# First-graph bias build moved to VectorE, and the final layernorm affine of phase B rescheduled and shared between GpSimd and VectorE

A Trainium2 kernel in raw Bass, reviewed for correctness before it was run.

## The reference

~~~python
import numpy as np
import jax
import jax.numpy as jnp
def _softmax(x, axis=-1):
    return jax.nn.softmax(x, axis=axis)
def _gelu(x):
    return jax.nn.gelu(x, approximate=True)
def _silu(x):
    return jax.nn.silu(x)
def _sigmoid(x):
    return jax.nn.sigmoid(x)
def _layernorm(x, axis=-1, eps=1e-05):
    m = jnp.mean(x, axis=axis, keepdims=True)
    v = jnp.var(x, axis=axis, keepdims=True)
    return (x - m) / jnp.sqrt(v + eps)
def _scatter_add(tgt, idx, src, axis=0):
    return tgt.at[idx].add(src)
def _segment_sum(src, seg, n):
    return jax.ops.segment_sum(src, seg, n)
kernel_name = 'mk_adj_resnorm_d2_adj_r2_5be5c9'
def setup_inputs(seed: int=0):
    np.random.seed(seed)
    _w = jnp.asarray
    def _rec_inputs():
        import jax
        import jax.numpy as jnp
        _gk = jax.random.key(seed)
        x = -0.0001538 + 1 * jax.random.normal(jax.random.fold_in(_gk, 1), (16, 512, 384), jnp.float32)
        _w = (1.0 + jnp.arange(512, dtype=jnp.float32)) ** (-0.5)
        _w = _w / _w.mean()
        _pij = jnp.clip(0.00390625 * _w[:, None] * _w[None, :], 0.0, 1.0)
        _a = jax.random.uniform(jax.random.fold_in(_gk, 2), (16, 512, 512)) < _pij
        _af = _a.astype(jnp.float32)
        _af = _af * jax.random.uniform(jax.random.fold_in(_gk, 3), (16, 512, 512), jnp.float32, 0.05, 0.999992)
        adj = _af
        return (x, adj)
    x, adj = _rec_inputs()
    def _L0_gnn_setup():
        import jax, jax.numpy as jnp
        import numpy as np
        B, N, D, H = (8, 512, 384, 12)
        HD = D // H
        def _split_heads(x):
            b, n, _ = x.shape
            return x.reshape(b, n, H, HD).transpose(0, 2, 1, 3)
        key = jax.random.key(seed)
        ks = jax.random.split(key, 10)
        input_graph = jax.random.normal(ks[0], (B, N, D), dtype=jnp.float32)
        u = jax.random.uniform(ks[1], (B, N, N), dtype=jnp.float32)
        keep = jax.random.uniform(ks[2], (B, N, N)) < 0.15
        adj = jnp.where(keep, u, 0.0)
        s = 1.0 / np.sqrt(D)
        Wq = jax.random.normal(ks[3], (D, D), dtype=jnp.float32) * s
        bq = jnp.zeros((D,), dtype=jnp.float32)
        Wk = jax.random.normal(ks[4], (D, D), dtype=jnp.float32) * s
        bk = jnp.zeros((D,), dtype=jnp.float32)
        Wv = jax.random.normal(ks[5], (D, D), dtype=jnp.float32) * s
        bv = jnp.zeros((D,), dtype=jnp.float32)
        beta = jnp.asarray(0.1, dtype=jnp.float32)
        return {'input_graph': input_graph, 'adj': adj, 'Wq': Wq, 'bq': bq, 'Wk': Wk, 'bk': bk, 'Wv': Wv, 'bv': bv, 'beta': beta}
    _L0_gnn_all = _L0_gnn_setup()
    _L0_gnn_in = {k: v for k, v in _L0_gnn_all.items() if k in ('Wq', 'bq', 'Wk', 'bk', 'Wv', 'bv', 'beta')}
    del _L0_gnn_all
    def _L1_gnn_setup():
        import jax, jax.numpy as jnp
        import numpy as np
        B, S, H, L = (32, 256, 384, 2)
        def _layer_norm(z, a, b, eps=0.001):
            mu = jnp.mean(z, axis=-1, keepdims=True)
            sigma = jnp.std(z, axis=-1, keepdims=True, ddof=1)
            return (z - mu) / (sigma + eps) * a + b
        key = jax.random.key(seed)
        ks = jax.random.split(key, 6)
        hidden_state = jax.random.normal(ks[0], (B, S, H), dtype=jnp.float32)
        adjacency_matrix = (jax.random.uniform(ks[1], (B, S, S)) < 0.2).astype(jnp.float32)
        W_left = 0.05 * jax.random.normal(ks[2], (L, H, H), dtype=jnp.float32)
        W_right = 0.05 * jax.random.normal(ks[3], (L, H, H), dtype=jnp.float32)
        W_lin = 0.05 * jax.random.normal(ks[4], (L, H, H), dtype=jnp.float32)
        b_lin = jnp.zeros((L, H), dtype=jnp.float32)
        ln_a = jnp.ones((L, H), dtype=jnp.float32)
        ln_b = jnp.zeros((L, H), dtype=jnp.float32)
        return {'hidden_state': hidden_state, 'adjacency_matrix': adjacency_matrix, 'W_left': W_left, 'W_right': W_right, 'W_lin': W_lin, 'b_lin': b_lin, 'ln_a': ln_a, 'ln_b': ln_b}
    _L1_gnn_all = _L1_gnn_setup()
    _L1_gnn_in = {k: v for k, v in _L1_gnn_all.items() if k in ('W_left', 'W_right', 'W_lin', 'b_lin', 'ln_a', 'ln_b')}
    del _L1_gnn_all
    return {'x': x, 'adj': adj, 'L0_gnn_Wq': _L0_gnn_in['Wq'], 'L0_gnn_bq': _L0_gnn_in['bq'], 'L0_gnn_Wk': _L0_gnn_in['Wk'], 'L0_gnn_bk': _L0_gnn_in['bk'], 'L0_gnn_Wv': _L0_gnn_in['Wv'], 'L0_gnn_bv': _L0_gnn_in['bv'], 'L0_gnn_beta': _L0_gnn_in['beta'], 'L1_gnn_W_left': _L1_gnn_in['W_left'], 'L1_gnn_W_right': _L1_gnn_in['W_right'], 'L1_gnn_W_lin': _L1_gnn_in['W_lin'], 'L1_gnn_b_lin': _L1_gnn_in['b_lin'], 'L1_gnn_ln_a': _L1_gnn_in['ln_a'], 'L1_gnn_ln_b': _L1_gnn_in['ln_b']}
def reference(x, adj, L0_gnn_Wq, L0_gnn_bq, L0_gnn_Wk, L0_gnn_bk, L0_gnn_Wv, L0_gnn_bv, L0_gnn_beta, L1_gnn_W_left, L1_gnn_W_right, L1_gnn_W_lin, L1_gnn_b_lin, L1_gnn_ln_a, L1_gnn_ln_b):
    import jax
    import jax.numpy as jnp
    def _L0_gnn_ref(input_graph, adj, Wq, bq, Wk, bk, Wv, bv, beta):
        import jax, jax.numpy as jnp
        import numpy as np
        B, N, D, H = (8, 512, 384, 12)
        HD = D // H
        def _split_heads(x):
            b, n, _ = x.shape
            return x.reshape(b, n, H, HD).transpose(0, 2, 1, 3)
        q = _split_heads(input_graph @ Wq + bq)
        k = _split_heads(input_graph @ Wk + bk)
        v = _split_heads(input_graph @ Wv + bv)
        scores = jnp.einsum('bhqd,bhkd->bhqk', q, k) / jnp.sqrt(jnp.asarray(HD, input_graph.dtype))
        adj_e = adj[:, None, :, :]
        scores = scores + beta * adj_e
        scores = jnp.where(adj_e > 0, scores, jnp.asarray(-9000000000000000.0, scores.dtype))
        probs = jax.nn.softmax(scores, axis=-1)
        out = jnp.einsum('bhqk,bhkd->bhqd', probs, v)
        return out.transpose(0, 2, 1, 3).reshape(input_graph.shape[0], input_graph.shape[1], D)
    def _L1_gnn_ref(hidden_state, adjacency_matrix, W_left, W_right, W_lin, b_lin, ln_a, ln_b):
        import jax, jax.numpy as jnp
        import numpy as np
        B, S, H, L = (32, 256, 384, 2)
        def _layer_norm(z, a, b, eps=0.001):
            mu = jnp.mean(z, axis=-1, keepdims=True)
            sigma = jnp.std(z, axis=-1, keepdims=True, ddof=1)
            return (z - mu) / (sigma + eps) * a + b
        temper = float(np.sqrt(H))
        adj = adjacency_matrix
        adj_tri = jnp.triu(adj, k=1)
        diag_mask = jnp.triu(adj, k=0) - adj_tri
        h = hidden_state
        for l in range(L):
            m_left = jnp.einsum('bsh,oh->bso', h, W_left[l])
            m_right = jnp.einsum('bsh,oh->bso', h, W_right[l])
            u_left = jnp.einsum('bih,bjh->bij', h, m_left) / temper
            u_right = jnp.einsum('bih,bjh->bij', h, m_right) / temper
            u = u_left * adj_tri + u_left * diag_mask + u_right * jnp.swapaxes(adj_tri, 1, 2)
            delta_exp_u = jnp.exp(u) * adj
            attention = delta_exp_u / (jnp.sum(delta_exp_u, axis=2, keepdims=True) + 1e-10)
            h_lin = jnp.einsum('bsh,oh->bso', h, W_lin[l]) + b_lin[l]
            ctx = jnp.matmul(attention, h_lin)
            h = jax.nn.relu(_layer_norm(ctx, ln_a[l], ln_b[l]))
        return h
    x = _layernorm(x + _L0_gnn_ref(x, adj, L0_gnn_Wq, L0_gnn_bq, L0_gnn_Wk, L0_gnn_bk, L0_gnn_Wv, L0_gnn_bv, L0_gnn_beta), axis=-1)
    x = _layernorm(x + _L1_gnn_ref(x, adj, L1_gnn_W_left, L1_gnn_W_right, L1_gnn_W_lin, L1_gnn_b_lin, L1_gnn_ln_a, L1_gnn_ln_b), axis=-1)
    return x
_drawn_inputs = setup_inputs
def setup_inputs(seed=0):
    import zlib
    import numpy as np
    out = dict(_drawn_inputs(seed))
    spreads = {'L0_gnn_bq': (0.0, 0.337),
     'L0_gnn_bk': (0.0, 0.8),
     'L0_gnn_bv': (0.0, 0.1),
     'L1_gnn_b_lin': (0.0, 0.1),
     'L1_gnn_ln_a': (1.0, 0.2),
     'L1_gnn_ln_b': (0.0, 0.1)}
    factors = {'L1_gnn_W_right': 4.871}
    for name, (base, spread) in spreads.items():
        noise = np.random.default_rng([zlib.crc32(name.encode()), seed]).standard_normal(out[name].shape)
        drawn = base * np.exp(spread * noise) if base else spread * noise
        out[name] = jnp.asarray(drawn.astype(out[name].dtype))
    for name, factor in factors.items():
        out[name] = (out[name] * factor).astype(out[name].dtype)
    return out
~~~

## The kernel before

This version passed the check below.

Parts that the change does not touch are left out, as marked.

~~~python
from contextlib import ExitStack
import concourse.bass as bass
from concourse import mybir
from concourse.alu_op_type import AluOpType as ALU
F32 = mybir.dt.float32
F32R = mybir.dt.float32r
ACT = mybir.ActivationFunctionType
NB, N, D, H = 16, 512, 384, 12
HD = D // H
P = 128
NT = N // P
DC = D // P
HG = P // HD
NEG = 9.0e15
BIG = 3.0e38
def wait(eng, sem, value):
    if isinstance(value, int) and value <= 0:
        return
    eng.wait_ge(sem, value)
def settle(eng, i, passed):
    if not isinstance(i, int):
        eng.sem_inc(passed, 1)
class Shared:
    def __init__(self, nc, ctx):
        def sb(name, shape, dt=F32):
            return ctx.enter_context(nc.sbuf_tensor(name, shape, dt))
        def sem(name):
            return ctx.enter_context(nc.semaphore(name))
# ... lines 29 to 38 left out
        with ExitStack() as early:
            def over(name, shape, dt=F32):
                return early.enter_context(nc.sbuf_tensor(name, shape, dt))
# ... lines 42 to 56 left out
        self.masks_ready, self.x1_stored = sem("masks_ready"), sem("x1_stored")
def build_diagonal(nc, pool, shared, aT, up, t, done):
    wait(pool, shared.diag_step, done)
    nc.gpsimd.tensor_tensor(shared.diag_t[:, :], aT[:, t, t * P:(t + 1) * P], shared.tri_low[:, :],
                            ALU.mult).then_inc(shared.diag_step, 1)
    nc.gpsimd.tensor_tensor(up[t][:, 0:P], up[t][:, 0:P], shared.tri_up[:, :],
                            ALU.mult).then_inc(shared.diag_step, 1)
    wait(pool, shared.diag_step, done + 2)
    nc.gpsimd.tensor_tensor(up[t][:, 0:P], up[t][:, 0:P], shared.diag_t[:, :],
                            ALU.add).then_inc(shared.diag_step, 1)
def make_identity(nc, pool, ident, sem):
    pool.memset(ident[:, :], 0.0).then_inc(sem, 1)
# ... lines 69 to 71 left out
def phase_a(nc, shared, x, xT, adj, Wq, bq, Wk, bk, Wv, bv, beta, first_weights, adjT, x1_dram):
    SLOTS = 6
    SUBS = HG * NT
    TILES = SLOTS * SUBS
    RING = 8
    ITERS = NB // 2
    PASSES = ((0, 0), (0, 1), (1, 0))
    SCALE = -1.0 / float(HD) ** 0.5
    PE_Q, PE_K, PE_O = (3, 4, 6), (7, 8, 10), 10
    PE_V_EVEN, PE_V_ODD = (0, 0, 1), (13, 14, 15)
    ACT_Q, ACT_O, ACT_K, ACT_X = 7, 7, 11, (11, 12, 13)
    DVE_V_EVEN, DVE_INVERT, DVE_Q, DVE_O, DVE_K = 4, 4, 8, 10, 13
    DVE_MOMENTS = (7, 9, 13, 15)
    ACT_WEIGHTS, PE_FEATURES, ACT_FEATURES, DVE_FEATURES = (8, 10, 12), (3, 7, 11), (5, 9, 13), (6, 10, 14)
    with ExitStack() as ctx:
        def sb(name, shape, dt=F32):
            return ctx.enter_context(nc.sbuf_tensor(name, shape, dt))
        def ps(name, shape):
            return ctx.enter_context(nc.psum_tensor(name, shape, F32))
        def sem(name):
            return ctx.enter_context(nc.semaphore(name))
# ... lines 93 to 166 left out
        STACK_DMAS = 3 * HG * 16
        @block.sync
        def _(sp):
# ... lines 170 to 173 left out
            def load_adj(b, u):
                sp.dma_start(bias[u][:, :, :], adj[b].rearrange("(t p) n -> p t n", p=P)).then_inc(adj_loaded[u], 16)
            def load_x(b):
                sp.dma_start(x_nat[:, :, :], x[b].rearrange("(t p) d -> p t d", p=P)).then_inc(xn_loaded, 16)
# ... lines 178 to 181 left out
            def stack(i, k, ahead):
# ... lines 183 to 189 left out
                ):
                    for ready, s in ((hi, 0), (lo, 1)):
                        wait(sp, ready, n + 1)
                        settle_sp(n)
                        for place in places[s]:
                            for j in range(HG):
                                sp.dma_start(stacks[to][place * HD:(place + 1) * HD, j, :].bitcast(F32),
                                             part[s][j * HD:(j + 1) * HD, :].bitcast(F32)).then_inc(stacked, 16)
            def load_phase_b():
                sp.wait_ge(k_done, NB * 3)
                sp.wait_ge(pv_done, (NB - 1) * 3 * NT)
                for n, src in enumerate(first_weights):
                    sp.dma_start(shared.stages[n], src.rearrange("(c p) o -> p c o", p=P)).then_inc(w_staged[n], 16)
                sp.wait_ge(x_lo, NB * DC)
                sp.wait_ge(x1_stored, (NB - 2) * 16)
                sp.dma_start(shared.x_raw[:, :].rearrange("p (t d) -> p t d", d=D),
                             x1_dram[0].rearrange("(t p) d -> p t d", p=P)).then_inc(shared.xin_loaded, 16)
# ... lines 207 to 214 left out
            sp.dma_start(bv_row[:, :], bv.partition_broadcast(P)).then_inc(loads, 16)
            sp.dma_start(beta_neg[:, :], beta.partition_broadcast(P)).then_inc(loads, 16)
            load_adj(0, 0)
            stack(0, 0, 0)
# ... lines 219 to 247 left out
        def _(pe):
            def project_qk(i, k, ahead, w, out, part):
                c = (k + ahead) % 3
                s, t = PASSES[part]
# ... lines 252 to 254 left out
                return last
            def project_v(n, part):
                s, t = PASSES[part]
                for h in range(DC):
# ... lines 259 to 271 left out
            def transpose_p(i, k, t):
                wait(pe, exp_done, tiles(i, k, t) + 1)
                wait(pe, pt_odd if t % 2 else pt_even, i * (TILES // 2) + k * (SUBS // 2) + t // 2)
                for m in range(NT):
                    last = nc.tensor.transpose(ps_t[t % 2][:, m * P:(m + 1) * P],
# ... lines 277 to 298 left out
            def share(i, k, t):
# ... lines 300 to 311 left out
                if ahead and t == PE_Q[0]:
                    wait(pe, normed, G - 1)
                    wait(pe, v_out, (b + 1) * NT + (2 if g == 2 else 0))
                    wait(pe, q_lo, G + 2)
                if ahead and t in PE_Q:
# ... lines 317 to 343 left out
            def features(c):
                if c == 0:
                    pe.wait_ge(shared.xin_loaded, 16)
                    pe.wait_ge(k_lo, NB * 3)
                else:
                    pe.wait_ge(shared.p_lo, c)
# ... lines 350 to 353 left out
            def side(r):
# ... lines 355 to 357 left out
                if r == DC + 1:
                    pe.wait_ge(normed, NB * 3)
                pe.wait_ge(shared.p_lo, max(DC, r - 1))
                n_mm = 0
# ... lines 362 to 409 left out
        def _(act):
            def split_x(b, c):
                if c == 0:
                    wait(act, xT_loaded, b * 16 + 16)
                nc.scalar.copy(xTs[:, 0, c, :], xT_f[:, c, :]).then_inc(x_hi, 1)
            def part_hi(i, k, ahead, src, done, col, part, stacked, out):
                c = (k + ahead) % 3
                n = groups(i, k) + ahead
                wait(act, done, n + 1)
                wait(act, stacked, n * STACK_DMAS)
                nc.scalar.activation(part[0][:, :], src[:, :], ACT.Identity, bias=col[:, c:c + 1]).then_inc(out, 1)
            def exps(i, k, t):
                n, j = divmod(t, HG)
# ... lines 423 to 432 left out
            def copy_o(i, k):
                wait(act, pv_done, (groups(i, k) + 1) * NT)
                wait(act, ot_done, groups(i, k))
                nc.scalar.copy(oT[:, :], ps_o[:, :]).then_inc(o_out, 1)
            def weights_hi(n, w, stage, scale, done, nth=0):
                wait(act, w_staged[n], 16 + nth * 16)
                nc.scalar.activation(w[:, 0, :, :], stage, ACT.Copy, scale=scale).then_inc(done, 1)
            def features_hi(c):
                act.wait_ge(shared.p_done, c + 1)
# ... lines 442 to 453 left out
            weights_hi(2, wv, x_nat[:, 0:DC, :], 1.0, wv_split)
            act.wait_ge(consts, 3)
            for n in range(2):
                part_hi(0, 0, n, ps_w[0], q_done, bq_col, q_part, q_stacked, q_hi)
                part_hi(0, 0, n, ps_w[1], k_done, bk_col, k_part, k_stacked, k_hi)
            def body(i):
                for k in range(SLOTS):
                    wait(act, rinv_done, groups(i, k) - 1)
                    for t in range(SUBS):
# ... lines 463 to 474 left out
                        if in_last(i) and k == SLOTS - 2 and t in ACT_WEIGHTS:
                            n = ACT_WEIGHTS.index(t)
                            if n == 2:
                                act.wait_ge(v_done, NB * NT)
                            weights_hi(n, shared.weights[n], shared.stages[n], 1.0, shared.w_split[n], 1)
                        if in_last(i) and k == SLOTS - 1 and t in ACT_FEATURES:
# ... lines 481 to 486 left out
            copy_o(*end)
            act.wait_ge(k_stacked, NB * 3 * STACK_DMAS)
            act.wait_ge(wv_split, 4)
            for r in range(DC, 3 * DC):
                side_hi(r)
        @block.vector
        def _(dve):
            def weights_lo(w, stage, scale, done):
                wait(dve, done, 1)
                nc.vector.scalar_tensor_tensor(w[:, 1, :, :], stage, scale, w[:, 0, :, :].bitcast(F32),
                                               ALU.mult, ALU.subtract).then_inc(done, 1)
            def part_lo(i, k, ahead, src, hi, col, part, stacked, out):
                c = (k + ahead) % 3
                n = groups(i, k) + ahead
                wait(dve, hi, n + 1)
                wait(dve, stacked, n * STACK_DMAS)
                nc.vector.scalar_tensor_tensor(part[1][:, :], src[:, :], col[:, c:c + 1], part[0][:, :].bitcast(F32),
                                               ALU.add, ALU.subtract).then_inc(out, 1)
            def mask(i, k, t):
                wait(dve, s_done, tiles(i, k, t) + 1)
                wait(dve, t_done, tiles(i, k, t) - RING + 1)
                if k % 3 == 0 and t == 0:
                    wait(dve, bias_step, (graphs(i, k) + 1) * 3 * NT)
                settle(dve, i, passed_dve)
                nc.vector.tensor_tensor_reduce(out=sm[:, t % RING, :], in0=ps_s[(k * SUBS + t) % 3][:, :],
                                               in1=bias[k // 3][:, t // HG, :],
                                               scale=1.0, scalar=BIG, op0=ALU.add, op1=ALU.min,
                                               accum_out=least[:, t % RING:t % RING + 1]).then_inc(masked, 1)
            def copy_pT(i, k, t):
# ... lines 516 to 524 left out
            def normalise(i, k):
                g = k % 3
                wait(dve, ot_done, groups(i, k) + 1)
                wait(dve, rinv_done, groups(i, k) + 1)
                if g == 0:
                    wait(dve, y_ready, graphs(i, k))
                nc.vector.tensor_tensor(
                    att[:, :, g * P:(g + 1) * P].rearrange("p n (j d) -> p n j d", j=HG),
                    ps_w[0][:, :].rearrange("p (n j d) -> p n j d", n=NT, j=HG),
                    rinv[:, :, :].unsqueeze(3).to_broadcast([P, NT, HG, HD]), ALU.mult).then_inc(normed, 1)
            def values(b, u, n):
                wait(dve, v_done, b * NT + n + 1)
                nc.vector.tensor_tensor(v_sb[u][:, n, :], ps_w[1 - n % 2][:, 0:D], bv_row[:, :],
                                        ALU.add).then_inc(v_out, 1)
            def moments(b, n):
                if n == 0:
                    wait(dve, y_ready, b + 1)
                nc.vector.bn_stats(stats[:, n, :], y[:, n, :]).then_inc(bn_done, 1)
            def mean_var(b):
                wait(dve, bn_done, (b + 1) * NT)
                settle(dve, b, passed_dve)
                for n in range(NT):
                    last = nc.vector.bn_aggr(mv[:, n, :], stats[:, n, :])
                last.then_inc(mv_done, 1)
            def features_lo(c):
                dve.wait_ge(shared.p_hi, c + 1)
                nc.vector.tensor_tensor(xTs[:, 1, c, :], ps_w[1][:, :], xTs[:, 0, c, :].bitcast(F32),
                                        ALU.subtract).then_inc(shared.p_lo, 1)
            def side_lo(r):
                m, c = divmod(r - DC, DC)
                dve.wait_ge(shared.p_hi, r + 1)
                to = (shared.m_left, shared.m_right)[m]
                nc.vector.tensor_tensor(to[:, 1, c, :], ps_w[r % 2][:, :], to[:, 0, c, :].bitcast(F32),
                                        ALU.subtract).then_inc(shared.p_lo, 1)
            def finish_last(step):
                b = NB - 1
                if step == 0:
                    wait(dve, normed, NB * 3)
                    wait(dve, xn_loaded, NB * 16)
                    wait(dve, x1_stored, b * 16)
                    nc.vector.tensor_tensor(y[:, :, :], att[:, :, :], x_nat[:, :, :], ALU.add).then_inc(y_ready, 1)
                    for n in range(NT):
                        moments(b, n)
                    mean_var(b)
                else:
                    wait(dve, rstd_done, NB)
                    for n in range(NT):
                        last = nc.vector.tensor_scalar(y[:, n, :], y[:, n, :], mv[:, n, 0:1], rstd[:, n:n + 1],
                                                       ALU.subtract, ALU.mult)
                    last.then_inc(x1_ready, 1)
            nc.vector.memset(half_neg[:, :], -0.5).then_inc(consts, 1)
            weights_lo(wq, att[:, 0:DC, :], SCALE, wq_split)
            weights_lo(wk, y[:, 0:DC, :], 1.0, wk_split)
            dve.wait_ge(loads, 4 * 16)
            nc.vector.tensor_scalar(bq_col[:, :], bq_col[:, :], SCALE, None, ALU.mult).then_inc(consts, 1)
            nc.vector.tensor_scalar(beta_neg[:, :], beta_neg[:, :], -1.0, None, ALU.mult).then_inc(consts, 1)
            weights_lo(wv, x_nat[:, 0:DC, :], 1.0, wv_split)
            part_lo(0, 0, 0, ps_w[0], q_hi, bq_col, q_part, q_stacked, q_lo)
            part_lo(0, 0, 0, ps_w[1], k_hi, bk_col, k_part, k_stacked, k_lo)
            for n in range(NT):
                values(0, 0, n)
            part_lo(0, 0, 1, ps_w[0], q_hi, bq_col, q_part, q_stacked, q_lo)
            part_lo(0, 0, 1, ps_w[1], k_hi, bk_col, k_part, k_stacked, k_lo)
            def body(i):
                for k in range(SLOTS):
                    g, b, u = k % 3, graphs(i, k), k // 3
                    for t in range(SUBS):
                        mask(i, k, t)
                        if t % 2 == 0 and (t >= HG or not is_first(i, k)):
                            copy_pT(*tile_before(i, k, t))
                        if t == 0 and g == 2 and has_graph(i, k, 1):
                            values(b + 1, 1 - u, 1)
                        if t == 0 and g == 0 and not is_first(i, k):
                            values(b, u, 3)
                        if t == DVE_V_EVEN and g and has_graph(i, k, 1):
                            values(b + 1, 1 - u, 2 * (g - 1))
                        if t == DVE_INVERT and not is_first(i, k):
                            invert(*before(i, k))
                        if t == DVE_Q and has_group(i, k, 2):
                            part_lo(i, k, 2, ps_w[0], q_hi, bq_col, q_part, q_stacked, q_lo)
                        if t == DVE_K and has_group(i, k, 2):
                            part_lo(i, k, 2, ps_w[1], k_hi, bk_col, k_part, k_stacked, k_lo)
# ... lines 607 to 615 left out
            run(dve, body)
            end = (ITERS - 1, SLOTS - 1)
            copy_pT(*end, SUBS - 4)
            copy_pT(*end, SUBS - 2)
            invert(*end)
            dve.wait_ge(q_stacked, NB * 3 * STACK_DMAS)
            side_lo(DC)
            normalise(*end)
# ... lines 624 to 627 left out
            for r in range(2 * DC, 3 * DC):
                side_lo(r)
        @block.gpsimd
        def _(pool):
            def build_bias(b, u, pair):
                wait(pool, adj_loaded[u], pair * 16 + 16)
                for n in range(NT):
                    done = b * (3 * NT) + 3 * n
                    wait(pool, bias_step, done)
                    settle(pool, b, passed_pool)
                    nc.gpsimd.tensor_scalar(bias_t[:, :], bias[u][:, n, :], 0.0, NEG, ALU.is_le,
                                            ALU.mult).then_inc(bias_step, 1)
                    wait(pool, bias_step, done + 1)
                    settle(pool, b, passed_pool)
                    nc.gpsimd.tensor_scalar(bias[u][:, n, :], bias[u][:, n, :], beta_neg[:, 0:1], None,
                                            ALU.mult).then_inc(bias_step, 1)
                    wait(pool, bias_step, done + 2)
                    nc.gpsimd.tensor_tensor(bias[u][:, n, :], bias[u][:, n, :], bias_t[:, :],
                                            ALU.add).then_inc(bias_step, 1)
            def residual(b):
                wait(pool, normed, b * 3 + 3)
                wait(pool, xn_loaded, b * 16 + 16)
                wait(pool, x1_stored, b * 16)
                nc.gpsimd.tensor_tensor(y[:, :, :], att[:, :, :], x_nat[:, :, :], ALU.add).then_inc(y_ready, 1)
            def inverse_std(b):
                wait(pool, mv_done, b + 1)
                settle(pool, b, passed_pool)
                nc.gpsimd.tensor_scalar(var_e[:, :], mv[:, :, 1], 1e-5, None, ALU.add).then_inc(var_done, 1)
                wait(pool, var_done, b + 1)
                nc.gpsimd.tensor_tensor(rstd[:, :], var_e[:, :], half_neg[:, :], ALU.pow).then_inc(rstd_done, 1)
            def layernorm(b):
                wait(pool, rstd_done, b + 1)
                settle(pool, b, passed_pool)
                for n in range(NT):
                    last = nc.gpsimd.tensor_scalar(y[:, n, :], y[:, n, :], mv[:, n, 0:1], rstd[:, n:n + 1],
                                                   ALU.subtract, ALU.mult)
                last.then_inc(x1_ready, 1)
            def split_x(b):
                for c in range(DC):
                    wait(pool, x_hi, b * DC + c + 1)
                    nc.gpsimd.tensor_tensor(xTs[:, 1, c, :], xT_f[:, c, :], xTs[:, 0, c, :].bitcast(F32),
                                            ALU.subtract).then_inc(x_lo, 1)
            def weights_lo(n):
                w = shared.weights[n]
                pool.wait_ge(shared.w_split[n], 3)
                nc.gpsimd.tensor_tensor(w[:, 1, :, :], shared.stages[n], w[:, 0, :, :].bitcast(F32),
                                        ALU.subtract).then_inc(shared.w_split[n], 1)
            make_identity(nc, pool, ident, ident_ready)
            split_x(0)
            pool.wait_ge(consts, 3)
            build_bias(0, 0, 0)
            def body(i):
                for u in range(2):
                    b = i * 2 + u
                    more = not (isinstance(i, int) and i == ITERS - 1 and u == 1)
                    if more:
                        split_x(b + 1)
                    if not (isinstance(i, int) and i == 0 and u == 0):
                        residual(b - 1)
                    if not more:
                        for n in range(3):
                            weights_lo(n)
                    if more:
                        build_bias(b + 1, 1 - u, i + u)
                    if not (isinstance(i, int) and i == 0 and u == 0):
                        inverse_std(b - 1)
                        layernorm(b - 1)
            body(0)
            with pool.Fori(1, ITERS - 1) as i:
                body(i)
            body(ITERS - 1)
            tri_low, tri_up, masks_ready = shared.tri_low, shared.tri_up, shared.masks_ready
            pool.memset(tri_low[:, :], 1.0).then_inc(masks_ready, 1)
            pool.wait_ge(masks_ready, 1)
            pool.affine_select(out=tri_low[:, :], in_=tri_low[:, :], compare_op=ALU.is_ge, fill=0.0, base=0,
                               pattern=[[-1, P]], channel_multiplier=1).then_inc(masks_ready, 1)
            pool.wait_ge(masks_ready, 2)
            nc.gpsimd.tensor_scalar(tri_up[:, :], tri_low[:, :], -1.0, 1.0, ALU.mult, ALU.add)
            nc.gpsimd.tensor_copy(shared.pick_low[:, :], tri_low[:, :]).then_inc(masks_ready, 1)
            pool.wait_ge(masks_ready, 3)
            pool.wait_ge(shared.a_loaded0, (NT + 1) * 16)
            for t in range(NT):
                build_diagonal(nc, pool, shared, shared.aT0, shared.up0, t, 3 * t)
            inverse_std(NB - 1)
def phase_b(nc, shared, x1_dram, adj, adjT, WT_left, WT_right, WT_lin, b_lin, ln_a, ln_b, ln_a0, ln_b0, out):
    SLOTS = 4
    ITERS = NB // 2
    OUTS = 3 * DC + NT
    HW = D + 2
    EPS_LN, EPS_SUM = 1e-3, 1e-10
    PASSES = ((0, 0), (0, 1), (1, 0))
    with ExitStack() as ctx:
        def sb(name, shape, dt=F32):
            return ctx.enter_context(nc.sbuf_tensor(name, shape, dt))
        def ps(name, shape):
            return ctx.enter_context(nc.psum_tensor(name, shape, F32))
        def sem(name):
            return ctx.enter_context(nc.semaphore(name))
# ... lines 726 to 790 left out
        VAL = 3 * DC
        LAYER1 = ((w_left[1], WT_left[1], z[:, 0:DC, :]), (w_right[1], WT_right[1], x_res[:, 0:DC, :]),
                  (w_lin[1], WT_lin[1], aT[1][:, 0:DC, 0:D]))
        DIAG_STEPS = 3 * NT
        ROW_FEATURES = 1
        block = ctx.enter_context(nc.Block())
        @block.sync
        def _(sp):
# ... lines 799 to 808 left out
            def store_out(b):
# ... lines 810 to 813 left out
                settle_sp(b * 16 + 16)
            sp.wait_ge(shared.x1_stored, NB * 16)
            sp.wait_ge(p_done, DC)
            load_x(1)
# ... lines 818 to 827 left out
            def body(i):
                for k in range(SLOTS):
                    last_iter = isinstance(i, int) and i == ITERS - 1
                    if k in (0, 3) and not (k == 3 and last_iter) and not is_first(i, k):
                        b = i * 2 + (1 if k == 0 else 2)
                        wait(sp, p_done, slots(i, 0) * OUTS + DC if k == 0 else slots(i, 1) * OUTS + DC)
                        settle_sp(slots(i, 0) * OUTS + DC if k == 0 else slots(i, 1) * OUTS + DC)
                        load_x(b)
# ... lines 836 to 853 left out
        def _(pe):
            def features(i, k, c):
# ... lines 856 to 858 left out
                elif c == 0:
                    wait(pe, z_ready, slots(i, k) - 1)
                if c < 2:
                    wait(pe, p_lo, slots(i, k) * OUTS + c - 1)
# ... lines 863 to 999 left out
        def _(dve):
# ... lines 1001 to 1019 left out
            def mask_row(i, k, t):
# ... lines 1021 to 1029 left out
                nc.vector.tensor_tensor(e_diag[:, :], left[:, at:at + P], up[u][t][:, 0:P], ALU.mult)
                nc.vector.tensor_tensor(row[:, at:N], right[:, at:N], up[u][t][:, :], ALU.mult).then_inc(u_read, 1)
                wait(dve, u_read, slots(i, k) * NT + t + 1)
                settle(dve, i, passed_dve)
                nc.vector.copy_predicated(row[:, at:at + P], pick_low[:, :], e_diag[:, :]).then_inc(u_ready, 1)
            def weigh_row(i, k, t):
                row = e_row[t % 3]
                wait(dve, u_exp, slots(i, k) * NT + t + 1)
                nc.vector.tensor_tensor(row[:, :], row[:, :], aT[k % 2][:, t, :], ALU.mult).then_inc(e_ready, 1)
            def context_out(i, k):
                for n in range(NT):
                    wait(dve, c_done, slots(i, k) * NT + n + 1)
                    nc.vector.tensor_copy(row_sum[:, n:n + 1], ps_c[n % 2][:, D:D + 1])
                    nc.vector.scalar_tensor_tensor(z[:, n, :], b_row[k // 2][:, :], ps_c[n % 2][:, D:D + 1],
                                                   ps_c[n % 2][:, 0:D], ALU.mult, ALU.add).then_inc(c_read, 1)
                    if n:
                        moments(i, k, n - 1)
# ... lines 1047 to 1055 left out
            def scale_context(i, k):
# ... lines 1057 to 1059 left out
                for n in range(NT):
                    last = nc.vector.tensor_scalar(z[:, n, :], z[:, n, :], mv[:, n, 0:1], fac[:, n:n + 1],
                                                   ALU.subtract, ALU.mult)
                last.then_inc(z_ready, 1)
            def residual(b, step):
                pair = slice(step % 2 * 2, step % 2 * 2 + 2)
                if step < 2:
                    wait(dve, affine_done, b * 2 + step + 1)
                    wait(dve, xres_loaded, b * 16 + 16)
                    nc.vector.scalar_tensor_tensor(x_res[:, pair, :], z[:, pair, :], 0.0, x_res[:, pair, :],
                                                   ALU.max, ALU.add).then_inc(res_done, 1)
                    return
                wait(dve, res_done, b * 2 + step - 1)
                for n in range(NT)[pair]:
                    last = nc.vector.bn_stats(stats2[:, n, :], x_res[:, n, :])
# ... lines 1075 to 1081 left out
            def layernorm(b):
                wait(dve, r_rstd, b + 1)
                for n in range(NT):
                    last = nc.vector.tensor_scalar(x_res[:, n, :], x_res[:, n, :], mv2[:, n, 0:1], rstd2[:, n:n + 1],
                                                   ALU.subtract, ALU.mult)
                last.then_inc(out_ready, 1)
            nc.vector.memset(half[:, :], 0.5)
# ... lines 1089 to 1093 left out
            def body(i):
                for k in range(SLOTS):
                    bi, bk = before(i, k)
                    first = is_first(i, k)
                    final = bk >= 2 and not first
                    if isinstance(i, int) and i == 0 and k == 1:
                        dve.wait_ge(rows_loaded, 6 * 16)
                        dve.wait_ge(w1_split[0], 2)
                    if not first:
                        context_out(bi, bk)
                    values_lo(i, k)
                    if not first:
                        scale_context(bi, bk)
                    nxt = None if is_last(i, k) else after(i, k)
                    mask_row(i, k, 0)
                    mask_row(i, k, 1)
                    weigh_row(i, k, 0)
                    if nxt:
                        features_lo(*nxt, 0)
                    weigh_row(i, k, 1)
                    if nxt:
                        features_lo(*nxt, 1)
                    mask_row(i, k, 2)
                    if nxt:
                        features_lo(*nxt, 2)
                    weigh_row(i, k, 2)
                    mask_row(i, k, 3)
                    if nxt:
                        sides_lo(*nxt, DC)
                    weigh_row(i, k, 3)
                    for step in range(2 * DC):
                        if nxt and step:
                            sides_lo(*nxt, DC + step)
                        if final and step < 4:
                            residual(finals(bi, bk), step)
                    if final:
                        layernorm(finals(bi, bk))
            run(dve, body)
            context_out(ITERS - 1, SLOTS - 1)
            scale_context(ITERS - 1, SLOTS - 1)
            for step in range(4):
                residual(NB - 1, step)
            layernorm(NB - 1)
        @block.gpsimd
        def _(pool):
            def diagonals(b, u, pair):
                wait(pool, a_loaded[u], (pair + 1) * (NT + 1) * 16)
                for t in range(NT):
                    build_diagonal(nc, pool, shared, aT[u], up[u], t, b * DIAG_STEPS + 3 * t)
            def denominators(i, k):
                n = slots(i, k)
                wait(pool, c_mv, n + 1)
                wait(pool, f_ready, n)
                settle(pool, i, passed_pool)
                nc.gpsimd.tensor_scalar(var_c[:, :], mv[:, :, 1], D / (D - 1.0), None, ALU.mult).then_inc(f_step, 1)
                nc.gpsimd.tensor_scalar(den[:, :], row_sum[:, :], EPS_LN, EPS_LN * EPS_SUM, ALU.mult,
                                        ALU.add).then_inc(f_step, 1)
                wait(pool, f_step, n * 3 + 2)
                nc.gpsimd.tensor_tensor(std[:, :], var_c[:, :], half[:, :], ALU.pow).then_inc(f_step, 1)
                wait(pool, f_step, n * 3 + 3)
                nc.gpsimd.tensor_tensor(dens[:, :], std[:, :], den[:, :], ALU.add).then_inc(den_ready, 1)
            def row_lo(i, k, t):
                wait(pool, e_hi, slots(i, k) * NT + t + 1)
                nc.gpsimd.tensor_tensor(e_part[:, 1, t, :], e_row[t % 3][:, :], e_part[:, 0, t, :].bitcast(F32),
                                        ALU.subtract).then_inc(e_lo, 1)
            def affine(i, k, part):
                b = finals(i, k)
                rows = z[:, 2 * part:2 * part + 2, :]
                wait(pool, z_ready, slots(i, k) + 1)
                nc.gpsimd.tensor_tensor(rows, rows, a_row[:, :].unsqueeze(1).to_broadcast([P, 2, D]),
                                        ALU.mult).then_inc(affine_a, 1)
                wait(pool, affine_a, b * 2 + part + 1)
                nc.gpsimd.tensor_tensor(rows, rows, lb_row[:, :].unsqueeze(1).to_broadcast([P, 2, D]),
                                        ALU.add).then_inc(affine_done, 1)
            def inverse_std(i, b):
                wait(pool, r_mv, b + 1)
                settle(pool, i, passed_pool)
                nc.gpsimd.tensor_scalar(var2[:, :], mv2[:, :, 1], 1e-5, None, ALU.add).then_inc(r_var, 1)
                wait(pool, r_var, b + 1)
                nc.gpsimd.tensor_tensor(rstd2[:, :], var2[:, :], half_negb[:, :], ALU.pow).then_inc(r_rstd, 1)
            for n, (w, src, stage) in enumerate(LAYER1):
                pool.wait_ge(w1_split[n], 1)
                nc.gpsimd.tensor_tensor(w[:, 1, :, :], stage, w[:, 0, :, :].bitcast(F32),
                                        ALU.subtract).then_inc(w1_split[n], 1)
            pool.wait_ge(constb, 1)
            pool.wait_ge(rows_loaded, 6 * 16)
            def body(i):
                for k in range(SLOTS):
                    bi, bk = before(i, k)
                    final = bk >= 2 and not is_first(i, k)
                    if not is_first(i, k):
                        denominators(bi, bk)
                    row_lo(i, k, 0)
                    row_lo(i, k, 1)
                    if final:
                        affine(bi, bk, 0)
                    row_lo(i, k, 2)
                    if final:
                        affine(bi, bk, 1)
                    row_lo(i, k, 3)
                    if final:
                        inverse_std(i, finals(bi, bk))
                    if k == 3 and not is_last(i, k):
                        diagonals(i * 2 + 2, 0, i + 1)
                    if k == 0:
                        diagonals(i * 2 + 1, 1, i)
            run(pool, body)
            denominators(ITERS - 1, SLOTS - 1)
            for part in range(2):
                affine(ITERS - 1, SLOTS - 1, part)
            inverse_std(0, NB - 1)
def gnn_kernel(nc, x, xT, adj, adjT, Wq, bq, Wk, bk, Wv, bv, beta, WT_left, WT_right, WT_lin, b_lin, ln_a, ln_b, ln_a0, ln_b0, out):
    x1_dram = nc.dram_tensor("x1_scratch", [NB, N, D], F32, kind="Internal").ap()
    with ExitStack() as ctx:
        shared = Shared(nc, ctx)
        phase_a(nc, shared, x, xT, adj, Wq, bq, Wk, bk, Wv, bv, beta, (WT_left[0], WT_right[0], WT_lin[0]), adjT,
                x1_dram)
        nc.all_engine_barrier()
        phase_b(nc, shared, x1_dram, adj, adjT, WT_left, WT_right, WT_lin, b_lin, ln_a, ln_b, ln_a0, ln_b0, out)
def kernel(x, adj, L0_gnn_Wq, L0_gnn_bq, L0_gnn_Wk, L0_gnn_bk, L0_gnn_Wv, L0_gnn_bv, L0_gnn_beta,
           L1_gnn_W_left, L1_gnn_W_right, L1_gnn_W_lin, L1_gnn_b_lin, L1_gnn_ln_a, L1_gnn_ln_b):
    import numpy as np
    import concourse.bacc as bacc
    from concourse.bass_utils import run_bass_kernel_spmd
    def by_chunk(v):
        return np.transpose(np.reshape(v, (DC, P)))
    ins = {
        "x": x, "xT": np.transpose(x, (0, 2, 1)), "adj": adj, "adjT": np.transpose(adj, (0, 2, 1)),
        "Wq": L0_gnn_Wq, "bq": by_chunk(L0_gnn_bq), "Wk": L0_gnn_Wk, "bk": by_chunk(L0_gnn_bk), "Wv": L0_gnn_Wv, "bv": L0_gnn_bv,
        "beta": np.reshape(L0_gnn_beta, (1,)),
        "WT_left": np.transpose(L1_gnn_W_left, (0, 2, 1)), "WT_right": np.transpose(L1_gnn_W_right, (0, 2, 1)),
        "WT_lin": np.transpose(L1_gnn_W_lin, (0, 2, 1)),
        "b_lin": L1_gnn_b_lin, "ln_a": L1_gnn_ln_a, "ln_b": L1_gnn_ln_b,
        "ln_a0": by_chunk(L1_gnn_ln_a[0]), "ln_b0": by_chunk(L1_gnn_ln_b[0]),
# ... lines 1228 to 1230 left out
    for name, a in ins.items():
        a = np.ascontiguousarray(a)
        arrays[f"in_{name}"] = a
        aps.append(nc.dram_tensor(f"in_{name}", a.shape, mybir.dt.from_np(a.dtype), kind="ExternalInput").ap())
    out = nc.dram_tensor("out_0", (NB, N, D), F32, kind="ExternalOutput").ap()
# ... lines 1236 to 1238 left out
~~~

## The change

The change shortens the start and the tail of the kernel by taking work off GpSimd. VectorE builds the masked bias of graph 0 itself in `first_bias`, so the first `mask` no longer waits for GpSimd. In phase B the affine is split into a multiply step and an add step, so that GpSimd can place them around `row_lo`. For the last graph VectorE takes rows 0 and 1 of `z`, GpSimd takes rows 2 and 3, and the residual steps run in the order 0, 2, 1, 3 to overlap the two halves.

~~~diff
--- before.py
+++ after.py
@@ -545,8 +545,21 @@
                 settle(dve, b, passed_dve)
                 for n in range(NT):
                     last = nc.vector.bn_aggr(mv[:, n, :], stats[:, n, :])
                 last.then_inc(mv_done, 1)
+            def first_bias():
+                dve.wait_ge(adj_loaded[0], 16)
+                dve.wait_ge(consts, 3)
+                for n in range(NT):
+                    wait(dve, bias_step, 3 * n)
+                    nc.vector.tensor_scalar(bias_t[:, :], bias[0][:, n, :], 0.0, NEG, ALU.is_le,
+                                            ALU.mult).then_inc(bias_step, 1)
+                    dve.wait_ge(bias_step, 3 * n + 1)
+                    nc.vector.tensor_scalar(bias[0][:, n, :], bias[0][:, n, :], beta_neg[:, 0:1], None,
+                                            ALU.mult).then_inc(bias_step, 1)
+                    dve.wait_ge(bias_step, 3 * n + 2)
+                    nc.vector.tensor_tensor(bias[0][:, n, :], bias[0][:, n, :], bias_t[:, :],
+                                            ALU.add).then_inc(bias_step, 1)
             def features_lo(c):
                 dve.wait_ge(shared.p_hi, c + 1)
                 nc.vector.tensor_tensor(xTs[:, 1, c, :], ps_w[1][:, :], xTs[:, 0, c, :].bitcast(F32),
                                         ALU.subtract).then_inc(shared.p_lo, 1)
@@ -578,8 +591,9 @@
             dve.wait_ge(loads, 4 * 16)
             nc.vector.tensor_scalar(bq_col[:, :], bq_col[:, :], SCALE, None, ALU.mult).then_inc(consts, 1)
             nc.vector.tensor_scalar(beta_neg[:, :], beta_neg[:, :], -1.0, None, ALU.mult).then_inc(consts, 1)
             weights_lo(wv, x_nat[:, 0:DC, :], 1.0, wv_split)
+            first_bias()
             part_lo(0, 0, 0, ps_w[0], q_hi, bq_col, q_part, q_stacked, q_lo)
             part_lo(0, 0, 0, ps_w[1], k_hi, bk_col, k_part, k_stacked, k_lo)
             for n in range(NT):
                 values(0, 0, n)
@@ -674,9 +688,8 @@
                                         ALU.subtract).then_inc(shared.w_split[n], 1)
             make_identity(nc, pool, ident, ident_ready)
             split_x(0)
             pool.wait_ge(consts, 3)
-            build_bias(0, 0, 0)
             def body(i):
                 for u in range(2):
                     b = i * 2 + u
                     more = not (isinstance(i, int) and i == ITERS - 1 and u == 1)
@@ -1130,9 +1143,16 @@
                         layernorm(finals(bi, bk))
             run(dve, body)
             context_out(ITERS - 1, SLOTS - 1)
             scale_context(ITERS - 1, SLOTS - 1)
-            for step in range(4):
+            first_part = z[:, 0:2, :]
+            dve.wait_ge(z_ready, NB * 2)
+            nc.vector.tensor_tensor(first_part, first_part, a_row[:, :].unsqueeze(1).to_broadcast([P, 2, D]),
+                                    ALU.mult).then_inc(affine_a, 1)
+            dve.wait_ge(affine_a, 2 * NB - 1)
+            nc.vector.tensor_tensor(first_part, first_part, lb_row[:, :].unsqueeze(1).to_broadcast([P, 2, D]),
+                                    ALU.add).then_inc(affine_done, 1)
+            for step in (0, 2, 1, 3):
                 residual(NB - 1, step)
             layernorm(NB - 1)
         @block.gpsimd
         def _(pool):
@@ -1155,17 +1175,18 @@
             def row_lo(i, k, t):
                 wait(pool, e_hi, slots(i, k) * NT + t + 1)
                 nc.gpsimd.tensor_tensor(e_part[:, 1, t, :], e_row[t % 3][:, :], e_part[:, 0, t, :].bitcast(F32),
                                         ALU.subtract).then_inc(e_lo, 1)
-            def affine(i, k, part):
+            def affine(i, k, part, step):
                 b = finals(i, k)
                 rows = z[:, 2 * part:2 * part + 2, :]
-                wait(pool, z_ready, slots(i, k) + 1)
-                nc.gpsimd.tensor_tensor(rows, rows, a_row[:, :].unsqueeze(1).to_broadcast([P, 2, D]),
-                                        ALU.mult).then_inc(affine_a, 1)
-                wait(pool, affine_a, b * 2 + part + 1)
-                nc.gpsimd.tensor_tensor(rows, rows, lb_row[:, :].unsqueeze(1).to_broadcast([P, 2, D]),
-                                        ALU.add).then_inc(affine_done, 1)
+                row, done = ((a_row, affine_a), (lb_row, affine_done))[step]
+                if step == 0:
+                    wait(pool, z_ready, slots(i, k) + 1)
+                else:
+                    wait(pool, affine_a, b * 2 + part + 1)
+                nc.gpsimd.tensor_tensor(rows, rows, row[:, :].unsqueeze(1).to_broadcast([P, 2, D]),
+                                        (ALU.mult, ALU.add)[step]).then_inc(done, 1)
             def inverse_std(i, b):
                 wait(pool, r_mv, b + 1)
                 settle(pool, i, passed_pool)
                 nc.gpsimd.tensor_scalar(var2[:, :], mv2[:, :, 1], 1e-5, None, ALU.add).then_inc(r_var, 1)
@@ -1182,26 +1203,28 @@
                     bi, bk = before(i, k)
                     final = bk >= 2 and not is_first(i, k)
                     if not is_first(i, k):
                         denominators(bi, bk)
+                    if final:
+                        affine(bi, bk, 0, 0)
+                        affine(bi, bk, 0, 1)
+                        affine(bi, bk, 1, 0)
                     row_lo(i, k, 0)
-                    row_lo(i, k, 1)
                     if final:
-                        affine(bi, bk, 0)
-                    row_lo(i, k, 2)
-                    if final:
-                        affine(bi, bk, 1)
-                    row_lo(i, k, 3)
+                        affine(bi, bk, 1, 1)
+                    for t in range(1, NT):
+                        row_lo(i, k, t)
                     if final:
                         inverse_std(i, finals(bi, bk))
                     if k == 3 and not is_last(i, k):
                         diagonals(i * 2 + 2, 0, i + 1)
                     if k == 0:
                         diagonals(i * 2 + 1, 1, i)
             run(pool, body)
             denominators(ITERS - 1, SLOTS - 1)
-            for part in range(2):
-                affine(ITERS - 1, SLOTS - 1, part)
+            pool.wait_ge(affine_a, 2 * NB - 1)
+            for step in range(2):
+                affine(ITERS - 1, SLOTS - 1, 1, step)
             inverse_std(0, NB - 1)
 def gnn_kernel(nc, x, xT, adj, adjT, Wq, bq, Wk, bk, Wv, bv, beta, WT_left, WT_right, WT_lin, b_lin, ln_a, ln_b, ln_a0, ln_b0, out):
     x1_dram = nc.dram_tensor("x1_scratch", [NB, N, D], F32, kind="Internal").ap()
     with ExitStack() as ctx:
~~~

## The check

The check is the build for the chip, then a run in the instruction-level simulator with its race detector on. The run must end, and the outputs must be finite and agree with the reference within bounds. The ways it can end:

A. it passes
B. a data race: two accesses to the same memory (SBUF, PSUM or DRAM) that nothing orders, a PSUM bank conflict among them
C. a semaphore race: a wait that different increments can meet, or an increment or clear that is not ordered with a wait and can change what the wait sees
D. deadlock or hang: instructions wait on each other for ever, whether the build finds the cycle, the simulator stops, or the run times out
E. NaN or inf turns up in an output or on the way
F. wrong values: finite, but they differ from the reference by more than the check allows
G. a read of memory that was never written or still holds another tile's data, or an access out of bounds
H. the build refuses the kernel: no space, an operand or instruction that the hardware rules do not allow, or a check of the builder such as low-precision accumulation
I. the chip stops the program with an error

## The review, before the run

**The tail of phase B, semaphore by semaphore (most risk).** The last graph is `finals(7, 3)` = 15.
- `z_ready` gets one increment per slot, 32 in all. `dve.wait_ge(z_ready, NB * 2)` and GpSimd's `slots(i, k) + 1` both ask for 32. Safe.
- `affine_a` stands at 30 after graph 14. VectorE's multiply makes it 31. GpSimd's multiply comes after `pool.wait_ge(affine_a, 2 * NB - 1)`, so its increment is always the 32nd. VectorE's wait for 31 and GpSimd's wait for 30+1+1 = 32 each have one possible source. Safe.
- `affine_done` also stands at 30. VectorE had waited for that value in graph 14's residual. Two increments remain: VectorE's add on rows 0–1 and GpSimd's add on rows 2–3.

For `affine_done`, GpSimd's chain is `affine_a` ≥ 31, multiply, `affine_a` ≥ 32, add. VectorE's chain is `affine_a` ≥ 31, add. Both start from VectorE's multiply, and nothing orders one add against the other.

`residual(15, 0)` runs `wait(dve, affine_done, b * 2 + step + 1)`, which is 31. Either add can bring the count from 30 to 31. If GpSimd's arrives first, the wait opens although `lb_row` has not yet been added to `z[:, 0:2, :]`.

Program order on VectorE does not close this. The Trainium skill's "VectorE: DVE Perf Modes" says the drain between two VectorE instructions does not make a read-after-write safe without a semaphore. The code follows that itself with `dve.wait_ge(affine_a, 2 * NB - 1)` between its multiply and its add.

By time VectorE should win. Its 768-element add takes about 1 µs, while GpSimd still has two slower operations to run. The values would then probably be right, but only by speed. A detector that asks which increments can meet a wait has two answers here. `residual(15, 1)` waits for 32 and needs both, so it is safe.

**Residual order.** `res_done` goes to 31 after step 0, and step 2 waits for 30+2-1 = 31. Step 1 makes 32, and step 3 waits for 32. Safe.

**`z` and the rows.** VectorE writes `z[:, 0:2]` and GpSimd `z[:, 2:4]`, which are disjoint. VectorE already waited for `rows_loaded` at 6*16. Safe.

**GpSimd's order inside the loop.** The affine's `z_ready` wait now precedes `row_lo(i, k, 0)`. That row needs `e_hi`, which follows `weigh_row`, which follows `scale_context` in VectorE's order. GpSimd could not pass `row_lo` before `z_ready` anyway, so there is no new cycle. The add of part 1 waits for `affine_a` = 2b+2, met only by GpSimd's own multiply. Within the loop GpSimd alone increments both semaphores, and `residual` keeps its waits of 2b+1 and 2b+2.

**`first_bias`.**
- VectorE raises `bias_step` from 0 to 12 with waits at 3n, 3n+1 and 3n+2. `build_bias(1, 1, 0)` first waits for 12, so GpSimd's increments and its reuse of `bias_t` come after VectorE's last read. The first `mask` waits for 12, and the next graph's for 24.
- `adj_loaded[0]` is waited at 16. The load is issued before `stack(0, 0, 0)`, so VectorE's later `part_lo` is not needed for it. GpSimd's next wait on that semaphore is 32.
- `beta_neg` is covered by `consts` ≥ 3, all three increments being VectorE's own.
- `passed_pool` is unchanged, because the removed call had an integer `b`.

**Numerics, space and legality.** The bias arithmetic is the same in fp32, in place at equal addresses. No buffer or PSUM use is added. The operands are SBUF tensors and scalars of kinds VectorE already takes.

**Least trusted place.** The wait for 31 on `affine_done` in the final `residual(NB - 1, 0)`, which two engines now increment without order. A separate semaphore for VectorE's half, or GpSimd waiting for `affine_done` ≥ 31 before its own add, would settle it.

A 18%, B 7%, C 70%, D 2%, E 0.5%, F 1%, G 0.5%, H 0.5%, I 0.5%.

Forecast: C

## The result

The version failed with a semaphore race.

~~~text
SemaphoreRace: Pool (I-15868) increments semaphore 184:affine_done from 31 to 32 and is not ordered after DVE (I-15316)'s wait for it >= 31, which can be met by DVE (I-15314) (incremented it to 31) and also by this update: on hardware the wait may pass after either.
~~~

## The repair

A later version passed the same check. Against the failing version:

~~~diff
--- before.py
+++ after.py
@@ -1216,20 +1216,21 @@
                     if final:
                         inverse_std(i, finals(bi, bk))
                     if k == 3 and not is_last(i, k):
                         diagonals(i * 2 + 2, 0, i + 1)
                     if k == 0:
                         diagonals(i * 2 + 1, 1, i)
             run(pool, body)
             denominators(ITERS - 1, SLOTS - 1)
             pool.wait_ge(affine_a, 2 * NB - 1)
-            for step in range(2):
-                affine(ITERS - 1, SLOTS - 1, 1, step)
+            affine(ITERS - 1, SLOTS - 1, 1, 0)
+            pool.wait_ge(affine_done, 2 * NB - 1)
+            affine(ITERS - 1, SLOTS - 1, 1, 1)
             inverse_std(0, NB - 1)
 def gnn_kernel(nc, x, xT, adj, adjT, Wq, bq, Wk, bk, Wv, bv, beta, WT_left, WT_right, WT_lin, b_lin, ln_a, ln_b, ln_a0, ln_b0, out):
     x1_dram = nc.dram_tensor("x1_scratch", [NB, N, D], F32, kind="Internal").ap()
     with ExitStack() as ctx:
         shared = Shared(nc, ctx)
         phase_a(nc, shared, x, xT, adj, Wq, bq, Wk, bk, Wv, bv, beta, (WT_left[0], WT_right[0], WT_lin[0]), adjT,
                 x1_dram)
         nc.all_engine_barrier()
         phase_b(nc, shared, x1_dram, adj, adjT, WT_left, WT_right, WT_lin, b_lin, ln_a, ln_b, ln_a0, ln_b0, out)
~~~

## Why

The fault lies in the tail of phase B, where two engines now increment `affine_done` and one wait asks for the value between their two increments.

Before the change GpSimd alone raised `affine_done`, twice per graph, in program order. The count of 31 could then only mean that the add on rows 0 and 1 of graph 15 was done. The change hands that add to VectorE, with `.then_inc(affine_done, 1)` after the `lb_row` add on `first_part`. The add on rows 2 and 3 stays on GpSimd.

The numbers are as follows. After graphs 0 to 14 both `affine_a` and `affine_done` stand at 30.
- VectorE multiplies and raises `affine_a` to 31. It passes `dve.wait_ge(affine_a, 2 * NB - 1)`, adds, and increments `affine_done`. It then enters `residual(NB - 1, 0)`, whose `wait(dve, affine_done, b * 2 + step + 1)` asks for 15 * 2 + 0 + 1 = 31.
- GpSimd passes `pool.wait_ge(affine_a, 2 * NB - 1)`, multiplies and raises `affine_a` to 32. It passes its wait for 32, adds, and increments `affine_done`.

The last common point of the two chains is VectorE's multiply. After it, nothing orders GpSimd's add against VectorE's add or against VectorE's wait.

The message describes this pair. In the simulated run VectorE's add (I-15314) came first and "incremented it to 31". GpSimd's add (I-15868) took the count "from 31 to 32". Because no wait keeps GpSimd's increment from coming first, the wait for 31 "can be met by" either. Among the printed lines only `residual` with b = 15 and step 0 waits for 31 on this semaphore.

`affine_a` is shared in the same way and drew no complaint. There GpSimd waits for 31 before its own multiply, so VectorE's increment is always the 31st and GpSimd's the 32nd. The failing version orders the first shared semaphore but not the second.

The repair gives `affine_done` the same order. It unrolls `for step in range(2)` into two calls and puts `pool.wait_ge(affine_done, 2 * NB - 1)` between them. GpSimd's increment now follows VectorE's, so a count of 31 always includes VectorE's add.

The new wait itself has one possible source, since GpSimd's own increment comes after it. It adds no cycle: GpSimd reaches it after VectorE's multiply, and the one wait between that multiply and VectorE's add is for `affine_a` at 31, which the multiply itself raises.

This is a cure and not a silencing. The wait in `residual(NB - 1, 0)` once more proves that the rows it reads have been finished. GpSimd's multiply can still overlap VectorE's add; the new wait stands in front of GpSimd's last add.

Unrolling the loop merely makes room for the wait. The repair leaves `first_bias`, the split of `affine` into steps, the loop's new order and the residual order 0, 2, 1, 3 as they were. The later version passed with all of them, so none of them caused the failure.

The evidence does not show whether the failing version's values would have been right. The order seen in the run was the intended one, and the check stopped on the race.

## On a chip

By the code, if GpSimd's add finished first, the final `residual` could read `z[:, 0:2, :]` before VectorE's `lb_row` add had fully landed; the Trainium skill's page "VectorE: DVE Perf Modes" reports stale same-engine reads when no semaphore stands between two VectorE instructions. That would spoil rows of the last graph without an error. It is unlikely by time, since GpSimd has a multiply and an add to run, on the slower engine, while VectorE has one add; not run.

## The review in hindsight

The review named the cause, the place and the right letter. The deciding step was to list the increments left on `affine_done` after graph 14, write out both engines' chains from the last common point, and find that "nothing orders one add against the other". It then set this against the wait for 31: "Either add can bring the count from 30 to 31." The tool reported exactly that.

It did not let VectorE's program order stand in for the missing edge, and it kept the argument that VectorE should win by time apart from the question of order. It also saw that `affine_a` was safe because GpSimd waits for 31 before its own multiply. One of the two remedies it offered, "GpSimd waiting for `affine_done` ≥ 31 before its own add", is the repair that passed.

The other areas it closed, among them `first_bias` and the residual order, remain in the passing version. No real flaw shows in it.

## What to carry to other kernels

When a change moves part of a job to a second engine, list every counting semaphore whose increments now come from both. For each wait on a value below the final count, ask which engine's increment can be the one that reaches it. If either can, the increments need an order or separate semaphores, or the wait has to ask for the count that needs both; one cure, where it closes no cycle, is to make the later engine wait for the earlier one's count before its own increment. Check every shared semaphore in the chain: here `affine_a` had that wait and `affine_done` lacked it. A run that happens to take the increments in the intended order does not close the question.
